# A change to a kernel

A Trainium2 kernel in raw Bass. Each change is traced through the code before it is run; then its result is given, and at the end why.

## The inputs

The reference program's inputs, by name, type and shape:

~~~text
L0_attn_x: float32 [8, 512, 128]
L0_attn_proj_mat: float32 [8, 128]
L0_attn_Wq: float32 [128, 128]
L0_attn_bq: float32 [128]
L0_attn_Wk: float32 [128, 128]
L0_attn_bk: float32 [128]
L0_attn_Wv: float32 [128, 128]
L0_attn_bv: float32 [128]
L0_attn_Wo: float32 [128, 128]
L0_attn_bo: float32 [128]
L0_ffn_W1: float32 [8, 128, 512]
L0_ffn_b1: float32 [8, 512]
L0_ffn_W2: float32 [8, 512, 128]
L0_ffn_b2: float32 [8, 128]
L0_ffn_Wr: float32 [128, 8]
L0_ffn_br: float32 [8]
~~~

## The kernel

This version passes the check below. Parts that the changes do not touch are left out, as marked.

~~~python
import math
from contextlib import ExitStack
import concourse.bass as bass
from concourse import mybir
F32 = mybir.dt.float32
U32 = mybir.dt.uint32
BF16 = mybir.dt.bfloat16
F16 = mybir.dt.float16
ALU = mybir.AluOpType
ACT = mybir.ActivationFunctionType
AX = mybir.AxisListType
P = 128
BATCH, LEN = 8, 512
LT = LEN // P
# ... lines 15 to 18 left out
PADH = P // G
FEAT = 128
SPL = 3
PADW = PADH + DH
STK = SPL * SPL * DH
EXP, HID, HT = 8, 512, 4
UC = 1024
UNITS = 2 * HG * G * LEN // UC
# ... lines 27 to 29 left out
KV_LAST = [5, 5, 6, 7, 8, 9, 10, 11]
N_WLOADS = 12
N_SETUP = 8
POOL_SQ = (1, 3, 4, 6, 8, 10, 12)
TURN = 1.0 / (2.0 * math.pi * math.sqrt(DH))
MAGIC = 12582912.0
TWO_PI = 6.2831850051879883
EPS = 1e-5
KV_SCALE = 1.0 / FEAT
MAGIC_LAST = 0.5 - 1.0 / 256
TOPK = 2
ROWS = BATCH * LEN
REGION = ROWS + P
XW = P + 3
N_TILES = 72
RUN = 71
UNROLL = 8
RING_X = UNROLL
QUAD = UNROLL // 2
AHEAD = 2
SEND_LAG = 3
# ... lines 51 to 56 stand in the diff
ADDS_ON_DVE = (0, 1, 2, 3, 5, 19, 20, 27, 28, 29, 30, 31, 32, 33, 34)
SENDS_AT = 27
SUMS_ON_PE = (4, 6, 7)
LAST_CUT = 3
def slot(phase, u):
    return (UNITS * phase + u) % RING
def before(u, pool):
    return sum((x in POOL_SQ) == pool for x in range(u))
def build(nc, x, proj, Wq, bq, Wk, bk, Wv, bv, Wo, bo, W1, b1, W2, b2, Wr, br,
          c_ident, c_negi, c_mask, c_iota, c_base, c_tile, c_tri, c_tok, c_pad, out):
    parts_dram = nc.dram_tensor("parts_dram", [BATCH, 2, SPL, P, LEN], BF16).ap()
    routed_dram = nc.dram_tensor("routed_dram", [(EXP + 1) * REGION, XW], F32).ap()
    expert_dram = nc.dram_tensor("expert_dram", [TOPK * ROWS + N_TILES * P, P], F32).ap()
    x_rows = x.rearrange("b (p t) d -> b p t d", t=LT)
    out_rows = out.rearrange("b (p t) d -> b p t d", t=LT)
    ctx = ExitStack()
    with ctx:
        def sb(name, shape, dt=F32):
# ... lines 75 to 108 left out
        xr_T = sb("xr_T", [P, LEN])
# ... lines 110 to 112 left out
        pick_no = sb("pick_no", [P, LT, TOPK])
        hot = sb("hot", [P, TOPK, LT, EXP])
        picks = sb("picks", [P, LT * EXP], F16)
        slot_m = sb("slot_m", [P, LT, EXP])
        slot_k = sb("slot_k", [P, TOPK, LT, EXP])
        slots = sb("slots", [P, TOPK, LT], U32)
        b1_raw = sb("b1_raw", [EXP * HT, P])
        b1_s = sb("b1_s", [P, EXP * HT])
# ... lines 121 to 126 left out
        xT = sb("xT", [P, LEN])
        qk_f = sb("qk_f", [P, 2, LEN])
        parts = sb("parts", [P, 2, SPL, LEN], BF16)
        stk = sb("stk", [STK, 2, HG, G, LEN], BF16)
        experts = sb("experts", [P, EXP, WROW])
        n_sel = SPL * G * STK
        sel = experts[:, 0, 0:n_sel // 2].bitcast(BF16).rearrange("p (i g r) -> p i g r", i=SPL, g=G)
        v_pad = sb("v_pad", [P, LT, G, HG * PADW])
        turns = sb("turns", [P, 2, UC], F16)
        feats = sb("feats", [P, HALF, 2, UC])
        kvT = sb("kvT", [P, 2, FEAT])
        c_sum = sb("c_sum", [P, 1])
        kv_c = sb("kv_c", [P, P])
        kv_pad = sb("kv_pad", [P, 2, G, HG * PADW])
        outT = sb("outT", [P, LEN])
        y = sb("y", [P, LT, P])
        stats = sb("stats", [P, LT, 6])
        mv = sb("mv", [P, LT, 2])
        rstd = sb("rstd", [P, LT])
        shift = sb("shift", [P, LT])
        fflat = feats[:, :, :, :].rearrange("p a b c -> p (a b c)")
        free_at = [0]
        def take(n):
# ... lines 150 to 156 stand in the diff
        hidT = take(2 * HID).rearrange("p (r n) -> p r n", r=2)
        first_pick = take(UNROLL).rearrange("p (r n) -> p r n", r=UNROLL)
        spare = take(UNROLL).rearrange("p (r n) -> p r n", r=UNROLL)
        gap = take(UNROLL).rearrange("p (r n) -> p r n", r=UNROLL)
        gate = take(UNROLL).rearrange("p (r n) -> p r n", r=UNROLL)
# ... lines 162 to 168 stand in the diff
            table_at[0] += n
            return tflat[:, table_at[0] - n:table_at[0]]
        ended = cut(EARLY_TILES * EXP).rearrange("p (i e) -> p i e", i=EARLY_TILES)
        tiles_f = cut(8 * EXP).rearrange("p (k e) -> p k e", k=8)
        e_f, start_f, row_f = (cut(EARLY_TILES) for _ in range(3))
        e_w, spare_f = (cut(N_TILES) for _ in range(2))
        tree = cut(EARLY_TILES * 4).rearrange("p (i k) -> p i k", i=EARLY_TILES)
        tab_row, tab_e = (cut(N_TILES).bitcast(U32) for _ in range(2))
        cnt, full, cum_a, cum_b, used, whole, gain, first_at = (tiles_f[:, k, :] for k in range(8))
        bias_part = (xT[:, :], x_in[:, :, :].rearrange("p t d -> p (t d)"))
        y_back = fflat[:, 0:BATCH * TOPK * LEN].rearrange("p (r k t d) -> p r k t d", r=BATCH, k=TOPK, t=LT)
        stats_f = take(BATCH * LT * 6).rearrange("p (r t n) -> p r t n", r=BATCH, t=LT)
        mv_f = take(BATCH * LT * 2).rearrange("p (r t n) -> p r t n", r=BATCH, t=LT)
        rstd_f = take(BATCH * LT).rearrange("p (r t) -> p r t", r=BATCH)
        shift_f = take(BATCH * LT).rearrange("p (r t) -> p r t", r=BATCH)
        ang = ctx.enter_context(nc.psum_tensor("ang", [P, 3, UC], F32))
        misc = ctx.enter_context(nc.psum_tensor("misc", [P, 2, 512], F32))
        banks = [ang[:, i // 2, (i % 2) * 512:(i % 2) * 512 + 512] for i in range(6)] + \
                [misc[:, i, :] for i in range(2)]
        raw_bank = banks[4:6]
        sel_out = ang[:, 1:3, :].rearrange("p s (g n) -> p (s g) n", n=LEN)
        xT_bank, h_bank, y_bank = banks[0:2], banks[2:4], banks[4:6]
        s = {n: sem(n) for n in (
# ... lines 192 to 198 left out
            "slotk_ok", "slots_ok", "scattered", "pads_at", "pads_in", "rt", "tab_ok",
            "et", "et_half", "w1_in", "w2_in", "b1_in", "b2_in", "b1_mm", "b1_ok", "bp_mm", "bp_ev", "b2_mm", "b2_ok", "gap_ok", "gate_ok", "xbg_ok",
            "xT_t", "xT_e", "h_t", "h_e", "y_t", "y_e", "w_ok", "xb_v", "xb_p", "pick1", "pick2", "y_at_ok",
# ... lines 202 to 206 left out
        x_in_sem = [sem(f"x_tile_in{r}") for r in range(RING_X)]
# ... lines 208 to 210 left out
        def wait(eng, name, per, b, off):
            sm = s[name] if isinstance(name, str) else name
            if isinstance(b, int):
                if per * b + off > 0:
                    eng.wait_ge(sm, per * b + off)
            else:
                eng.wait_ge(sm, b * per + off)
# ... lines 218 to 220 left out
                eng.sem_inc(s["held"], 1)
# ... lines 222 to 227 left out
        def back(i, r, n):
            return (i, r - n) if r >= n else (i - 1, r - n + UNROLL)
        def dense(pads):
            return pads.rearrange("p n (a w) -> p n a w", a=HG)[:, :, :, 0:DH]
        tile8 = [P, LT, EXP]
        def sum_parts(n):
            return (slice(0, LAST_CUT), slice(LAST_CUT, LT)) if n == BATCH - 1 else (slice(0, LT),)
        def sum_at(n, part):
            bank = banks[SUMS_ON_PE.index(n) + (part.start > 0)]
            return bank[:, part.start * P:part.stop * P]
        def summed_rows(n, t):
            if n not in SUMS_ON_PE:
                return y_back[:, n, 0, t, :]
            bank = banks[SUMS_ON_PE.index(n) + (n == BATCH - 1 and t >= LAST_CUT)]
            return bank[:, t * P:(t + 1) * P]
        def over(v, shape):
            return v.broadcast_to(shape)
        def tile_steps(steps):
            for n in range(RUN + SEND_LAG):
                steps(n, *divmod(n, UNROLL))
        def entries(engine, table, i, most):
# ... lines 249 to 254 stand in the diff
        def split(eng, b, side):
            wait(eng, "kq"[side] + "_ev", 1, b, 1)
            f = qk_f[:, side, :]
            p = parts[:, side, :, :]
            n = 3 * side
            eng.tensor_tensor(f, f, p[:, 0, :], ALU.subtract).then_inc(s["split"], 1)
            hold(eng, "split", 6, b, n + 1)
            eng.tensor_copy(p[:, 1, :], f).then_inc(s["split"], 1)
            wait(eng, "split", 6, b, n + 2)
            eng.tensor_tensor(p[:, 2, :], f, p[:, 1, :], ALU.subtract).then_inc(s["split"], 1)
        def add_bo(eng, b):
            eng.wait_ge(s["xload"], 16 * BATCH)
            eng.wait_ge(s["late_in"], 16 * 3)
            xb = x_all[:, b * LT:(b + 1) * LT, :]
            eng.tensor_tensor(xb, xb, over(bo_bc[:, :].unsqueeze(1), [P, LT, P]), ALU.add).then_inc(s["bo_ok"], 1)
        @block.sync
        def _(sp):
            sp.dma_start(w_raw[:, 0, :], Wk).then_inc(s["k_in"], 16)
            sp.dma_start(w_raw[:, 1, :], Wq).then_inc(s["qv_in"], 16)
            sp.dma_start(pr[:, 0, :], proj.unsqueeze(0).broadcast_to([SPL * SPL, DH, FEAT])).then_inc(s["proj_in"], 16)
            sp.dma_start(w_raw[:, 2, :], Wv).then_inc(s["qv_in"], 16)
# ... lines 276 to 278 left out
            ):
                sp.dma_start(dst, src).then_inc(s["late_in"], 16)
            def stack(b):
                def write(side):
                    hold(sp, "split", 6, b, 3 * side + 3)
                    dst = parts_dram[b, side].rearrange("i r n -> r i n")
                    sp.dma_start(dst, parts[:, side, :, :]).then_inc(s["parts_out"], 16)
                    hold(sp, "parts_out", 32, b, 16 * side + 16)
                def read(side, hg):
                    hold(sp, "angles", UNITS, b, HALF * side + 2 * hg + 2 - UNITS)
                    rows = parts_dram[b, side].rearrange("i (d h) n -> (i d) (h n)", d=DH)
                    src = rows[:, hg * G * LEN:(hg + 1) * G * LEN]
                    for j in range(SPL):
                        sp.dma_start(stk[j * SPL * DH:(j + 1) * SPL * DH, side, hg, :, :].rearrange("p g n -> p (g n)"),
# ... lines 293 to 295 left out
                    for hg in range(HG):
                        if b or side or hg:
                            read(side, hg)
            def load_x(b):
                hold(sp, "xT_mm", 1, b, 0)
                sp.dma_start(x_in[:, :, :], x_rows[b]).then_inc(s["xin_in"], 16)
            load_x(1)
            stack(0)
            for t in range(BATCH):
                sp.dma_start(x_all[:, t * LT:(t + 1) * LT, :], x_rows[t]).then_inc(s["xload"], 16)
            sp.dma_start(wr_s[:, :], Wr).then_inc(s["wload"], 16)
            sp.dma_start(br_bc[:, :], br.partition_broadcast(P)).then_inc(s["wload"], 16)
            for dst, src in ((iota[:, :], c_iota.partition_broadcast(P)), (base[:, :], c_base.partition_broadcast(P)),
                             (base_0[:, :], c_base.partition_broadcast(P)), (tile_no[:, :], c_tile.partition_broadcast(P)),
                             (tri[:, :], c_tri), (pad_rows[:, :], c_pad)):
                sp.dma_start(dst, src).then_inc(s["wload"], 16)
            own = c_tok.rearrange("(q t) s c -> s q t c", t=LT)
            for q in range(LT):
                sp.dma_start(rows_s[q * P // LT:(q + 1) * P // LT, :, P:P + 2], own[q]).then_inc(s["wload"], 16)
            def load_second(lo, hi):
                for x_e in range(lo, hi):
                    sp.dma_start(experts[:, x_e, AT_W2:AT_B2].rearrange("p (j d) -> p j d", j=HT),
                                 W2[x_e].rearrange("(j p) d -> p j d", p=P)).then_inc(s["w2_in"], 16)
            def load_first(lo, hi):
                sp.dma_start(experts[:, lo:hi, 0:HID], W1[lo:hi].rearrange("e d h -> d e h")).then_inc(s["w1_in"], 16)
            for b in range(1, BATCH - 1):
                load_x(b + 1)
                stack(b)
                if b <= 3:
                    load_second(3 * (b - 1), min(3 * b, EXP))
                else:
                    load_first(3 * (b - 4), min(3 * (b - 3), EXP))
                if b == 3:
                    sp.dma_start(experts[:, :, AT_B2:AT_B1], b2.unsqueeze(0).broadcast_to([P, EXP, P]))\
                        .then_inc(s["b2_in"], 16)
            stack(BATCH - 1)
            sp.dma_start(routed_dram[EXP * REGION:EXP * REGION + P, :], pad_rows[:, :]).then_inc(s["pads_in"], 16)
            sp.wait_ge(s["tab_ok"], 2)
            rows = entries(mybir.EngineType.SP, tab_row, 0, (EXP + 1) * REGION - P)
            sp.wait_ge(s["scattered"], 16 * TOPK * LT * EARLY_BATCHES)
            sp.wait_ge(s["out_mm"], HG * (BATCH - 1) + HG // 2)
            def load_tile(i, r, row):
                if i:
                    hold(sp, "xT_t", UNROLL, i, r + 1 - RING_X)
                    hold(sp, "y_at_ok", TOPK, i, r // QUAD + 1 - TOPK)
                    added(sp, UNROLL * i + r - RING_X)
                sp.dma_start(xg[:, r, :], routed_dram[bass.ds(row, P), :]).then_inc(x_in_sem[r], 16)
            for r in range(UNROLL):
                load_tile(0, r, rows[r])
            for i in range(1, N_TILES // UNROLL):
                if i == EARLY_TILES // UNROLL:
                    sp.wait_ge(s["pads_at"], 1)
                    ends = nc.values_load_multi_w_load_instructions(
                        ends_u[0:1, :], engines=[mybir.EngineType.SP], min_val=0, max_val=EXP * REGION - P)[1]
                    for end in ends:
                        sp.dma_start(routed_dram[bass.ds(end, P), :], pad_rows[:, :]).then_inc(s["pads_in"], 16)
                    sp.wait_ge(s["tab_ok"], 4)
                    sp.wait_ge(s["scattered"], 16 * TOPK * TILES)
                    sp.wait_ge(s["pads_in"], 16 * (EXP + 1))
                rows = entries(mybir.EngineType.SP, tab_row, i, (EXP + 1) * REGION - P)
                for r in range(UNROLL):
                    load_tile(i, r, rows[r])
            for r in range(UNROLL):
                sp.wait_ge(y_sem[r], 16 * ((RUN - r + UNROLL - 1) // UNROLL))
            back = expert_dram[0:TOPK * ROWS, :].rearrange("(k b p t) d -> b k p t d", k=TOPK, t=LT, p=P)
            for n in range(BATCH):
                for k in range(TOPK):
                    sp.dma_start(y_back[:, n, k, :, :], back[n, k]).then_inc(y_in_sem[n], 16)
            for n in range(BATCH):
                sp.wait_ge(s["fin_ok"], n + 1)
                if n == BATCH - 1:
                    sp.wait_ge(s["last_ok"], 1)
                sp.dma_start(out_rows[n], y_back[:, n, 1, :, :]).then_inc(s["stored"], 16)
            sp.wait_ge(s["stored"], 16 * BATCH)
        @block.tensor
        def _(pe):
# ... lines 372 to 375 left out
            def x_T(b, *free):
# ... lines 377 to 379 left out
                for t in range(LT):
                    mm = pe.transpose(misc[:, 0, t * P:(t + 1) * P], x_in[:, t, :], ident[:, :])
                mm.then_inc(s["xT_mm"], 1)
# ... lines 383 to 387 left out
            def v_product(b, bank, *free):
                wait(pe, *free)
                for t in range(LT):
                    mm = pe.matmul(misc[:, bank, t * P:(t + 1) * P], xT[:, t * P:(t + 1) * P], wT[:, 2, :],
                                   start=True, stop=True)
                mm.then_inc(s["v_mm"], 1)
            x_T(0)
            pe.wait_ge(s["qv_in"], 32)
            for i in (1, 2):
                mm = pe.transpose(raw_bank[1][:, (i - 1) * P:i * P], w_raw[:, i, :], ident[:, :])
            mm.then_inc(s["raw_T"], 1)
# ... lines 399 to 401 left out
            def wo_turn():
# ... lines 403 to 406 left out
                pe.transpose(misc[:, 0, P:P + EXP * HT], b1_raw[:, :], ident[0:EXP * HT, 0:EXP * HT])\
                    .then_inc(s["raw_T"], 1)
            def first_heads(i):
# ... lines 410 to 415 left out
                for g in range(G):
                    mm = pe.matmul(banks[2 + g][0:STK, :], sel[:, i, g, :], parts[:, 0, i, :],
                                   start=(i == 0), stop=(i == SPL - 1), skip_group_check=True)
                if i == SPL - 1:
                    mm.then_inc(s["sel_mm"], 1)
            def angles(b, ph, u):
# ... lines 422 to 430 left out
                if side == 0:
                    for t in range(2):
                        for g in range(G):
                            at = (t * G + g) * FEAT
                            tok = (2 * half + t) * P
                            mm = pe.matmul(a[:, at:at + FEAT], stk[:, 0, hg, g, tok:tok + P], proj_stk[:, :],
                                           start=(g == 0), stop=False, skip_group_check=True)
                else:
                    for t in range(2):
                        mm = pe.matmul(a[:, t * 512:(t + 1) * 512], proj_stk[:, :],
                                       stk[:, 1, hg, 2 * half + t, :], start=True, stop=False,
                                       skip_group_check=True)
                mm.then_inc(s["angles"], 1)
            def reduce_turns(b, ph, u):
                wait(pe, "rounded", UNITS, b, u + 1)
                for t in range(2):
                    mm = pe.matmul(ang[:, slot(ph, u), t * 512:(t + 1) * 512], negi[:, :],
                                   turns[:, u % 2, t * 512:(t + 1) * 512], start=False, stop=True,
                                   skip_group_check=True)
                mm.then_inc(s["reduced"], 1)
# ... lines 451 to 453 left out
            def kv_product(b, u, *free):
# ... lines 455 to 459 left out
                for t in range(2):
                    for g in range(G):
                        at = (t * G + g) * FEAT
                        mm = pe.matmul(misc[32 * g:32 * g + 32, 0, 0:2 * FEAT].rearrange("p (a m) -> p a m", a=2),
# ... lines 464 to 467 left out
                mm.then_inc(s["kvT_mm"], 1)
            def kv_turn(b):
# ... lines 470 to 473 left out
                for t in range(LT):
                    mm = pe.matmul(o[:, P:2 * P], minus_2[:, :], dense(v_pad[:, t, :, :]),
                                   start=False, stop=(t == LT - 1), skip_group_check=True)
                mm.then_inc(s["kv_mm"], 1)
# ... lines 478 to 481 left out
            def out_product(b, hg, a, *free):
# ... lines 483 to 490 left out
                for g in range(G):
                    mm = pe.matmul(misc[32 * g:32 * g + 32, 1, :], kv_pad[:, a, g, hg * PADH:(hg + 1) * PADH],
                                   feats[:, 2 * hg + g // 2, a, (g % 2) * LEN:(g % 2 + 1) * LEN],
                                   start=(hg == 0 and a == 0), stop=(hg == HG - 1 and a == 1),
                                   skip_group_check=True)
                if a == 1:
                    mm.then_inc(s["out_mm"], 1)
            def wo_product(b):
                wait(pe, "out_ev", 1, b, 1)
                for t in range(LT):
                    mm = pe.matmul(misc[:, 1, t * P:(t + 1) * P], outT[:, t * P:(t + 1) * P], woT[:, :],
                                   start=True, stop=True)
                mm.then_inc(s["wo_mm"], 1)
            def rows_T(b, *free):
                wait(pe, "xn_ok", 1, b, 1)
                wait(pe, *free)
                for t in range(LT):
                    mm = pe.transpose(misc[:, 1, t * P:(t + 1) * P], rows_s[:, t, 0:P], ident[:, :])
                mm.then_inc(s["xr_mm"], 1)
            def logits(b, *free):
                wait(pe, "xr_ev", 1, b, 1)
                wait(pe, *free)
                for t in range(LT):
                    mm = pe.matmul(misc[:, 1, t * EXP:(t + 1) * EXP], xr_T[:, t * P:(t + 1) * P], wr_s[:, :],
                                   start=True, stop=True)
                mm.then_inc(s["lg_mm"], 1)
            def ranks(b, *free):
                wait(pe, "picked", 1, b, 1)
                wait(pe, *free)
                o = misc[:, 1, :]
                n = LT * EXP
                pe.matmul(o[:, 0:n], tri[:, :], picks[:, :], start=True, stop=False, skip_group_check=True)
                for t in range(1, LT):
                    pe.matmul(o[:, t * EXP:n], ones_b[:, :], picks[:, 0:n - t * EXP],
                              start=False, stop=False, skip_group_check=True)
                for t in range(LT):
                    mm = pe.matmul(o[:, n:n + EXP], ones_b[:, :], picks[:, t * EXP:(t + 1) * EXP],
                                   start=False, stop=(t == LT - 1), skip_group_check=True)
                mm.then_inc(s["rk_mm"], 1)
            def bias_partial(h, *free):
                pe.wait_ge(s["w2_in"], 16 * EXP)
                pe.wait_ge(s["b1_ok"], 1)
                wait(pe, *free)
                for x_e in range(h * BIAS_E, (h + 1) * BIAS_E):
                    at = (x_e % BIAS_E) * P
                    for j in range(HT):
                        b1_col = b1_s[:, x_e * HT + j:x_e * HT + j + 1]
                        mm = pe.matmul(misc[32 * j:32 * j + 32, 0, at:at + P], b1_col.broadcast_to([P, 32]),
                                       experts[:, x_e, AT_W2 + j * P:AT_W2 + (j + 1) * P],
                                       start=True, stop=True, skip_group_check=True)
                mm.then_inc(s["bp_mm"], 1)
            def bias_final(h, *free):
                pe.wait_ge(s["bp_ev"], h + 1)
                wait(pe, *free)
                pe.matmul(misc[:, 1, :], part_32[:, :].broadcast_to([P, P]), bias_part[h], start=True, stop=True)\
                    .then_inc(s["b2_mm"], 1)
            def body(b, ph):
                first = isinstance(b, int) and b == 0
                last = isinstance(b, int) and b == BATCH - 1
                for u in range(UNITS):
                    angles(b, ph, u)
                    if not (first and u == 0):
                        reduce_turns(b, ph, u - 1)
                    if u == 0 and not first:
                        out_product(b - 1, 2, 0)
                    if last and u == 0:
                        bias_partial(0, "v_ev", 1, b, 1)
                    if u == 1 and not last:
                        x_T(b + 1, *(("q_ev", 1, b, 1) if first else ("v_ev", 1, b, 1)))
                    if first and u == 3:
# ... lines 561 to 590 left out
                        out_product(b, 0, 1)
                    if u == 14:
                        c_product(b)
                        out_product(b, 1, 0)
                    if u == 15:
                        out_product(b, 1, 1)
                        if not last:
                            v_product(b + 1, 0, "c_ev", 1, b, 1)
            first_heads(0)
            v_product(0, 1, "k_ev", 0, 0, 1)
            first_heads(1)
            first_heads(2)
            pe.wait_ge(s["setup"], N_SETUP)
            sequences(body)
            e = BATCH
            def x_turn(i, r):
                wait(pe, x_in_sem[r % RING_X], 16, i, 16 * (r // RING_X) + 16)
                wait(pe, "xT_e", UNROLL, i, r - 1)
# ... lines 609 to 635 stand in the diff
                    rows_T(e - 1, "y_ok", 1, e, 0)
                if n == 14:
                    logits(e - 1, "xr_ev", 1, e, 0)
# ... lines 639 to 647 stand in the diff
            x_turn(0, 0)
            x_turn(0, 1)
            out_product(e - 1, 3, 0)
            out_product(e - 1, 3, 1)
            tile_steps(steps)
            pe.wait_ge(s["xT_e"], RUN)
            pe.wait_ge(s["h_e"], RUN)
            for n in SUMS_ON_PE:
                pe.wait_ge(y_in_sem[n], 32)
                for part in sum_parts(n):
                    for k in range(TOPK):
                        mm = pe.matmul(sum_at(n, part), ident[:, :],
                                       y_back[:, n, k, part, :].rearrange("p t d -> p (t d)"),
                                       start=(k == 0), stop=(k == TOPK - 1))
                mm.then_inc(s["sum_mm"], 1)
        @block.scalar
        def _(act):
            def out_evac(b):
# ... lines 666 to 687 left out
            def rows_evac(b):
                wait(act, "xr_mm", 1, b, 1)
                act.activation(xr_T[:, :], misc[:, 1, :], ACT.Copy).then_inc(s["xr_ev"], 1)
            first_e = []
            def bias_evac(h):
                act.wait_ge(s["bp_mm"], h + 1)
                act.wait_ge(s["v_mm"], BATCH)
                act.activation(bias_part[h], misc[:, 0, :], ACT.Copy).then_inc(s["bp_ev"], 1)
            def normalize(b):
                wait(act, "ln_shift", 1, b, 1)
                wait(act, "scattered", 16 * TOPK * LT, b, 0)
# ... lines 699 to 704 left out
            for dst, src in ((bqk[0:1, :], bk.unsqueeze(0)), (bqk[1:2, :], bq.unsqueeze(0))):
# ... lines 706 to 715 left out
            for half in range(2):
                at = slice(half * LEN // 2, (half + 1) * LEN // 2)
                act.activation(stk[:, 0, 0, :, at], sel_out[0:STK, :, at], ACT.Copy).then_inc(s["sel_ev"], 1)
            def body(b, ph):
                first = isinstance(b, int) and b == 0
                last = isinstance(b, int) and b == BATCH - 1
                for u in range(UNITS):
                    if last and u in (1, 3):
                        bias_evac(u // 2)
                    if last and u == 14:
                        act.wait_ge(s["tab_ok"], 2)
                        first_e.extend(entries(mybir.EngineType.Activation, tab_e, 0, EXP - 1))
                    if u == 3 and not first:
                        out_evac(b - 1)
                    if u == 7 and not first:
                        normalize(b - 1)
                    if u in (6, 7) and not last:
                        proj_evac(b + 1, u - 6, 1)
                    if u == 8 and not first:
                        rows_evac(b - 1)
# ... lines 736 to 750 stand in the diff
                wait(act, "y_e", UNROLL, i, (q - 1) * QUAD)
                act.activation(gate[:, at, :], gap[:, at, :], ACT.Sigmoid, scale=2.0).then_inc(s["gate_ok"], 1)
                wait(act, "gate_ok", TOPK, i, q + 1)
            def scale_input(i, r):
                if r % QUAD == 0:
                    gates(i, r // QUAD)
                added(act, UNROLL * i + r)
                x_b = xb[:, r % W_RING, :]
                act.activation(x_b, x_b, ACT.Copy, scale=gate[:, r, :]).then_inc(s["xbg_ok"], 1)
            now_e = [first_e]
            def steps(n, i, r):
                if n and r == 0 and n < RUN:
                    if n == EARLY_TILES:
                        act.wait_ge(s["tab_ok"], 4)
                    now_e[0] = entries(mybir.EngineType.Activation, tab_e, i, EXP - 1)
                if n == 1:
                    out_evac(BATCH - 1)
                if n == 8:
                    normalize(BATCH - 1)
# ... lines 770 to 776 stand in the diff
            def final_norm(n):
                act.wait_ge(s["fin_shift"], n + 1)
                for t in range(LAST_CUT if n == BATCH - 1 else 0, LT):
                    ins = act.activation(y_back[:, n, 1, t, :], summed_rows(n, t), ACT.Identity,
                                         bias=shift_f[:, n, t:t + 1], scale=rstd_f[:, n, t:t + 1])
                ins.then_inc(s["fin_ok"], 1)
            for n in range(BATCH):
                final_norm(n)
        @block.vector
        def _(dve):
            dve.memset(zero_t[:, :], 0.0).then_inc(s["consts"], 1)
            dve.memset(minus_2[:, :], -2.0)
            dve.memset(minus_half[:, :], -0.5)
            dve.memset(eps_t[:, :], EPS)
            dve.memset(ones_b[:, :], 1.0)
            dve.memset(half_t[:, :], -0.5)
            dve.memset(part_32[:, :], 1.0 / 32)
            def x_evac(b):
                wait(dve, "xT_mm", 1, b, 1)
# ... lines 796 to 802 left out
            heads = ident[:, :].rearrange("p (d h) -> p h d", d=DH)[:, 0:G, :].unsqueeze(2)
            for i in range(SPL):
                rows = sel[:, i, :, :].rearrange("p g (j r) -> p g j r", j=SPL)[:, :, :, i * DH:(i + 1) * DH]
                ins = dve.tensor_copy(rows, over(heads, [P, G, SPL, DH]))
# ... lines 807 to 834 left out
            assert n_set[0] == N_SETUP
# ... lines 836 to 889 left out
            def take_logits(b):
                wait(dve, "lg_mm", 1, b, 1)
                dve.tensor_tensor(lg[:, :, :], misc[:, 1, 0:LT * EXP].rearrange("p (t e) -> p t e", e=EXP),
                                  over(br_bc[:, :].unsqueeze(1), tile8), ALU.add).then_inc(s["lg_ok"], 1)
# ... lines 894 to 904 left out
            def take_ranks(b):
                wait(dve, "rk_mm", 1, b, 1)
                wait(dve, "based", 1, b, 0)
                dve.tensor_tensor(slot_m[:, :, :], misc[:, 1, 0:n_picks].rearrange("p (t e) -> p t e", e=EXP),
                                  over(base[:, :].unsqueeze(1), tile8), ALU.add).then_inc(s["slot_ok"], 1)
# ... lines 910 to 917 left out
            def residual(b):
# ... lines 919 to 921 left out
                xb = x_all[:, b * LT:(b + 1) * LT, :] if isinstance(b, int) else x_all[:, bass.ds(b * LT, LT), :]
                dve.tensor_tensor(y[:, :, :], misc[:, 1, :].rearrange("p (t d) -> p t d", t=LT), xb, ALU.add)\
                    .then_inc(s["y_ok"], 1)
            def wo_evac():
                dve.wait_ge(s["raw_T"], 3)
                b1_T = misc[:, 0, P:P + EXP * HT]
                dve.tensor_copy(b1_s[:, :], b1_T)
                dve.tensor_scalar(experts[:, :, AT_B1:WROW], b1_T.rearrange("p (e j) -> p e j", e=EXP), -1.0, None,
                                  ALU.mult).then_inc(s["b1_ok"], 1)
                dve.tensor_copy(woT[:, :], misc[:, 0, 0:P]).then_inc(s["raw_ev"], 1)
            def bias_add(h):
                dve.wait_ge(s["b2_mm"], h + 1)
                dve.wait_ge(s["b2_in"], 16)
                b2_h = experts[:, h * BIAS_E:(h + 1) * BIAS_E, AT_B2:AT_B1]
# ... lines 936 to 942 left out
            late_n = N_TILES - EARLY_TILES
# ... lines 944 to 951 left out
            def ended_by(n, ends):
                cube = [P, n, EXP]
                rchain(dve.tensor_tensor(ended[:, 0:n, :], over(tile_no[:, 0:n].unsqueeze(2), cube),
                                         over(ends.unsqueeze(1), cube), ALU.is_ge))
            def begun(n, steps):
                cube = [P, n, EXP]
                rchain(dve.tensor_reduce(e_f[:, 0:n], ended[:, 0:n, :], AX.X, ALU.add))
                rchain(dve.tensor_tensor(ended[:, 0:n, :], ended[:, 0:n, :], over(steps.unsqueeze(1), cube), ALU.mult))
                rchain(dve.tensor_reduce(start_f[:, 0:n], ended[:, 0:n, :], AX.X, ALU.add))
            def late_counts():
                dve.wait_ge(s["tab_ok"], 2)
# ... lines 963 to 974 left out
            def late_table():
# ... lines 976 to 983 left out
                rchain(dve.tensor_scalar(e_w[:, EARLY_TILES:N_TILES], e_l, float(EXP - 1), None, ALU.min))
                dve.tensor_copy(tab_row[:, EARLY_TILES:N_TILES], r_l).then_inc(s["tab_ok"], 1)
                dve.tensor_copy(tab_e[:, EARLY_TILES:N_TILES], e_w[:, EARLY_TILES:N_TILES]).then_inc(s["tab_ok"], 1)
# ... lines 987 to 1019 left out
                        v_evac(0, 1)
                    if first and u == 3:
                        wo_evac()
                    if first and u in (13, 15):
                        add_bo(dve, (u - 13) // 2)
                    if u == 12:
                        kv_evac(b)
                    if u == 15 and not last:
                        v_evac(b + 1, 0)
            sequences(body)
            e = BATCH
            square(e, -2)
            square(e, -1)
            LAST_PIECES = ((1, residual), (2, statistics), (3, moments), (15, take_logits), (16, largest), (17, which),
                           (23, take_ranks), (24, move_base), (26, slot_numbers))
            LATE_TABLE = ((27, late_counts), (29, late_ends), (31, late_starts), (32, late_table))
            def x_evac_tile(i, r):
                wait(dve, "xT_t", UNROLL, i, r + 1)
                wait(dve, "h_t", UNROLL, i, r - 1)
# ... lines 1039 to 1049 stand in the diff
                now = 2 * QUAD * i + q * QUAD
                cols = (lambda v: v[:, now:now + QUAD].unsqueeze(2)) if isinstance(now, int) \
                    else (lambda v: v[:, bass.ds(now, QUAD)].unsqueeze(2))
                for r in range(q * QUAD, (q + 1) * QUAD):
                    wait(dve, x_in_sem[r], 16, i, 16)
                    wait(dve, y_sem[r], 16, i, 0)
                dve.tensor_tensor(first_pick[:, at, :], xg[:, at, P:P + 1], cols(e_w), ALU.is_equal)
                dve.scalar_tensor_tensor(out=spare[:, at, :], in0=xg[:, at, P:P + 1], scalar=0.0, in1=cols(spare_f),
                                         op0=ALU.is_lt, op1=ALU.mult).then_inc(s["pick1"], 1)
                wait(dve, "pick1", TOPK, i, q + 1)
                dve.scalar_tensor_tensor(out=gap[:, at, :], in0=first_pick[:, at, :], scalar=-0.5,
                                         in1=xg[:, at, P + 2:XW], op0=ALU.add, op1=ALU.mult).then_inc(s["gap_ok"], 1)
                wait(dve, "gap_ok", TOPK, i, q + 1)
                dve.scalar_tensor_tensor(out=first_pick[:, at, :], in0=first_pick[:, at, :], scalar=-float(ROWS),
                                         in1=xg[:, at, P + 1:P + 2], op0=ALU.mult, op1=ALU.add)\
                    .then_inc(s["pick2"], 1)
                wait(dve, "pick2", TOPK, i, q + 1)
                dve.tensor_tensor(y_at[:, at, :], first_pick[:, at, :], spare[:, at, :], ALU.add)\
                    .then_inc(s["y_at_ok"], 1)
            def output(i, r):
                wait(dve, "y_t", UNROLL, i, r + 1)
                wait(dve, "xbg_ok", UNROLL, i, r + 1)
                wait(dve, y_sem[r], 16, i, 0)
                dve.scalar_tensor_tensor(out=y_row[:, r, :], in0=y_bank[r % 2][:, 0:P], scalar=gate[:, r, :],
                                         in1=xb[:, r % W_RING, :], op0=ALU.mult, op1=ALU.add)\
                    .then_inc(s["y_e"], 1)
            def add_input(i, r):
# ... lines 1077 to 1083 stand in the diff
                    relu(i, r)
                if 1 <= n <= RUN:
                    output(*back(i, r, 1))
                if n + 1 in ADDS_ON_DVE:
                    add_input(*divmod(n + 1, UNROLL))
                for step, piece in LAST_PIECES:
                    if n == step:
                        piece(e - 1)
                for step, piece in LATE_TABLE:
                    if n == step:
                        piece()
                if n + 2 < RUN:
                    x_evac_tile(*divmod(n + 2, UNROLL))
                if r == AHEAD and n < RUN:
                    targets(i, 1)
                if r == AHEAD + QUAD and n + QUAD < RUN:
                    targets(i + 1, 0)
            targets(0, 0)
# ... lines 1102 to 1129 left out
        def _(pool):
# ... lines 1131 to 1161 left out
            def early_ends():
                n, cube = EARLY_TILES, [P, EARLY_TILES, EXP]
                pool.tensor_scalar(used, cum_a, -float(n), 0.0, ALU.add, ALU.max)
                chain(pool.tensor_tensor(ended[:, :, :], over(tile_no[:, 0:n].unsqueeze(2), cube),
                                         over(cum_a.unsqueeze(1), cube), ALU.subtract))
# ... lines 1167 to 1169 left out
                chain(pool.tensor_tensor(ended[:, :, :], ended[:, :, :], over(full.unsqueeze(1), cube), ALU.mult))
            def halved(dst):
# ... lines 1172 to 1175 left out
                chain(pool.tensor_tensor(dst.unsqueeze(2), tree[:, :, 0:1], tree[:, :, 1:2], ALU.add))
# ... lines 1177 to 1182 left out
            def early_table():
                n = EARLY_TILES
# ... lines 1185 to 1187 left out
                pool.tensor_copy(tab_e[:, 0:n], e_f)
# ... lines 1189 to 1191 left out
                pool.tensor_copy(tab_row[:, 0:n], row_f).then_inc(s["tab_ok"], 2)
# ... lines 1193 to 1216 left out
            def chosen(b):
                hold(pool, "idx_ok", 1, b, 1)
                pool.tensor_copy(pick_no[:, :, :], idx8[:, :, 0:TOPK]).then_inc(s["no_ok"], 1)
                wait(pool, "no_ok", 1, b, 1)
                for k in range(TOPK):
                    ins = pool.tensor_tensor(hot[:, k, :, :], over(iota[:, :].unsqueeze(1), tile8),
                                             over(pick_no[:, :, k:k + 1], tile8), ALU.subtract)
# ... lines 1224 to 1230 left out
                pool.tensor_copy(rows_s[:, :, P:P + 1], pick_no[:, :, 0:1])
                pool.tensor_scalar(rows_s[:, :, P + 1:P + 2], rows_s[:, :, P + 1:P + 2], float(LEN), None, ALU.add)\
                    .then_inc(s["meta"], 1)
            def slots_of_picks(b):
                wait(pool, "slot_ok", 1, b, 1)
                for k in range(TOPK):
                    ins = pool.tensor_tensor(slot_k[:, k, :, :], hot[:, k, :, :], slot_m[:, :, :], ALU.mult)
                ins.then_inc(s["slotk_ok"], 1)
            def send_rows(b, k, tiles=range(LT)):
                hold(pool, "slots_ok", 1, b, 1)
                hold(pool, "meta", 1, b, 1)
                for t in tiles:
                    pool.indirect_dma_start(routed_dram, bass.IndirectOffsetOnAxis(slots[:, k, t:t + 1], 0),
                                            rows_s[:, t, :], None).then_inc(s["scattered"], 16)
            sequences(body)
            square(BATCH, -2)
            square(BATCH, -1)
            def add_input(i, r):
# ... lines 1249 to 1255 stand in the diff
                    rsqrt(1, BATCH - 1, 0)
                if n == 19:
                    chosen(BATCH - 1)
                if n == 25:
                    slots_of_picks(BATCH - 1)
                if SENDS_AT <= n < SENDS_AT + TOPK * LT:
                    send_rows(BATCH - 1, (n - SENDS_AT) // LT, ((n - SENDS_AT) % LT,))
                if n < RUN and n not in ADDS_ON_DVE:
                    add_input(i, r)
                if n >= SEND_LAG:
                    j, q = back(i, r, SEND_LAG)
                    hold(pool, "y_e", UNROLL, j, q + 1)
                    hold(pool, "y_at_ok", TOPK, j, q // QUAD + 1)
                    pool.indirect_dma_start(expert_dram, bass.IndirectOffsetOnAxis(y_at[:, q, :], 0),
                                            y_row[:, q, :], None).then_inc(y_sem[q], 16)
            tile_steps(steps)
            def scale_and_shift(n):
                pool.wait_ge(s["fin_aggr"], n + 1)
# ... lines 1274 to 1284 left out
def constants():
# ... lines 1286 to 1291 left out
    tok[:, :, 1] = ROWS - LEN + np.arange(LT) * P + np.arange(P)[:, None]
    pad = np.zeros((P, XW), np.float32)
    pad[:, P] = -1.0
    pad[:, P + 1] = TOPK * ROWS + np.arange(P)
# ... lines 1296 to 1298 left out
def kernel(**inputs):
# ... lines 1300 to 1307 left out
    for name, a in every:
        arrays[name] = a
        args.append(nc.dram_tensor(name, a.shape, _mybir.dt.from_np(a.dtype), kind="ExternalInput").ap())
    args.append(nc.dram_tensor("out", (BATCH, LEN, P), F32, kind="ExternalOutput").ap())
# ... lines 1312 to 1314 left out
~~~

## The check

Each version is built for the chip and then run in the instruction-level simulator with its race detector on. The run must end, and the outputs must be finite and agree with the reference within bounds. A version can fail by a data race, a semaphore race, a deadlock, NaN or inf, wrong values, a read of memory that it has not written, or a refusal by the build. The simulator fills memory that was never written with NaN and refuses most reads of bytes that still belong to an earlier tile. The race detector takes semaphore waits and drains, with what follows from them, as order. Queue order serves between TensorE's matmuls and transposes, except in the row-tile case below; on another engine it does not order a compute instruction's write after an earlier compute instruction's read, whatever the distance. It also counts as data races, when nothing orders them, two engines on one PSUM bank and 32-partition quadrant, reads included; two matmuls from different row tiles of one tiling mode into one bank and quadrant; and two Pool instructions in which different Q7 cores both read or both write the same 16 partitions, the cores being counted from each operand's start partition. A wait on an engine's compute instruction covers its earlier compute instructions. Most reads of SBUF or PSUM bytes last written under another tensor's name are refused, padding included.

## Change 1, to the kernel above

~~~diff
--- before.py
+++ after.py
@@ -51,6 +51,7 @@
 AT_W2, AT_B2, AT_B1 = HID, 2 * HID, 2 * HID + P
 WROW = AT_B1 + HT
 W_RING = 4
+BROW = WROW - AT_B2
 EARLY_TILES = 40
 EARLY_BATCHES = 6
 BIAS_E = EXP // 2
@@ -150,7 +151,7 @@
             free_at[0] += n
             return fflat[:, free_at[0] - n:free_at[0]]
         fflat_early = HALF // 2 * 2 * UC
-        w_now = take(W_RING * WROW).rearrange("p (r n) -> p r n", r=W_RING)
+        b_now = take(W_RING * BROW).rearrange("p (r n) -> p r n", r=W_RING)
         xg = take(RING_X * XW).rearrange("p (r n) -> p r n", r=RING_X)
         xb = take(W_RING * P).rearrange("p (r n) -> p r n", r=W_RING)
         xgT = take(2 * P).rearrange("p (r n) -> p r n", r=2)
@@ -162,7 +163,7 @@
         y_at = take(UNROLL).rearrange("p (r n) -> p r n", r=UNROLL).bitcast(U32)
         assert free_at[0] <= fflat_early
         y_row = take(UNROLL * P).rearrange("p (r n) -> p r n", r=UNROLL)
-        assert free_at[0] >= BATCH * TOPK * LEN
+        take(max(0, BATCH * TOPK * LEN - free_at[0]))
         tflat = qk_f[:, :, :].rearrange("p s n -> p (s n)")
         table_at = [0]
         def cut(n):
@@ -249,6 +250,11 @@
             cols = table[0:1, i * UNROLL:(i + 1) * UNROLL] if isinstance(i, int) \
                 else table[0:1, bass.ds(i * UNROLL, UNROLL)]
             return nc.values_load_multi_w_load_instructions(cols, engines=[engine], min_val=0, max_val=most)[1]
+        def entry(engine, n):
+            return nc.values_load_multi_w_load_instructions(tab_e[0:1, n:n + 1], engines=[engine], min_val=0,
+                                                            max_val=EXP - 1)[1][0]
+        def expert(x_e):
+            return experts[:, bass.ds(x_e, 1), :].rearrange("p a n -> p (a n)")
         def sequences(body):
             for b in range(BATCH):
                 body(b, b % RING)
@@ -609,27 +615,26 @@
                 if i == 0 and r < 2:
                     pe.wait_ge(s["sines"], UNITS * BATCH - 1)
                 pe.transpose(xT_bank[r % 2][:, 0:P], xg[:, r % RING_X, 0:P], ident[:, :]).then_inc(s["xT_t"], 1)
-            def first_layer(i, r):
+            def first_layer(i, r, x_e):
                 wait(pe, "xT_e", UNROLL, i, r + 1)
-                wait(pe, "w_ok", UNROLL, i, r + 1)
                 wait(pe, "h_e", UNROLL, i, r - 1)
                 if i == 0 and r < 2:
                     pe.wait_ge(s["sines"], UNITS * BATCH)
                 for j in range(HT):
-                    mm = pe.matmul(h_bank[r % 2][:, j * P:(j + 1) * P], w_now[:, r % W_RING, j * P:(j + 1) * P],
+                    mm = pe.matmul(h_bank[r % 2][:, j * P:(j + 1) * P], expert(x_e)[:, j * P:(j + 1) * P],
                                    xgT[:, r % 2, :], start=True, stop=True)
                 mm.then_inc(s["h_t"], 1)
-            def second_layer(i, r):
+            def second_layer(i, r, x_e):
                 wait(pe, "h_e", UNROLL, i, r + 1)
                 wait(pe, "y_e", UNROLL, i, r - 1)
                 for j in range(HT):
                     mm = pe.matmul(y_bank[r % 2][:, 0:P], hidT[:, r % 2, j * P:(j + 1) * P],
-                                   w_now[:, r % W_RING, AT_W2 + j * P:AT_W2 + (j + 1) * P],
+                                   expert(x_e)[:, AT_W2 + j * P:AT_W2 + (j + 1) * P],
                                    start=(j == 0), stop=(j == HT - 1))
                 mm.then_inc(s["y_t"], 1)
             def steps(n, i, r):
                 if n < RUN:
-                    first_layer(i, r)
+                    first_layer(i, r, of_tile[n])
                 if n == 0:
                     wo_product(e - 1)
                 if n == 11:
@@ -639,9 +644,16 @@
                 if n == 22:
                     ranks(e - 1, "lg_ok", 1, e, 0)
                 if 1 <= n <= RUN:
-                    second_layer(*back(i, r, 1))
+                    second_layer(*back(i, r, 1), of_tile[n - 1])
                 if n + 2 < RUN:
                     x_turn(i, r + 2)
+                if n + 1 < RUN:
+                    if n + 1 == EARLY_TILES:
+                        pe.wait_ge(s["tab_ok"], 4)
+                    of_tile.append(entry(mybir.EngineType.PE, n + 1))
+            pe.wait_ge(s["tab_ok"], 2)
+            pe.wait_ge(s["w1_in"], 48)
+            of_tile = [entry(mybir.EngineType.PE, 0)]
             reduce_turns(e, e % RING, -1)
             out_product(e - 1, 2, 0)
             out_product(e - 1, 2, 1)
@@ -736,15 +748,12 @@
                     sines(b, ph, u)
             sequences(body)
             act.activation(warm[:, :], zero_t[:, :], ACT.Sigmoid)
-            act.wait_ge(s["w1_in"], 48)
             act.wait_ge(s["b2_ok"], 2)
             act.wait_ge(s["tab_ok"], 2)
             act.wait_ge(s["out_mm"], HG * (BATCH - 1) + HG // 2)
-            def weights(i, r, x_e):
+            def biases(i, r, x_e):
                 wait(act, "y_e", UNROLL, i, r + 1 - W_RING)
-                act.activation(w_now[:, r % W_RING, :],
-                               experts[:, bass.ds(x_e, 1), :].rearrange("p a n -> p (a n)"), ACT.Copy)\
-                    .then_inc(s["w_ok"], 1)
+                act.activation(b_now[:, r % W_RING, :], expert(x_e)[:, AT_B2:WROW], ACT.Copy).then_inc(s["w_ok"], 1)
             def gates(i, q):
                 at = slice(q * QUAD, (q + 1) * QUAD)
                 wait(act, "gap_ok", TOPK, i, q + 1)
@@ -770,7 +779,7 @@
                 if n == 12:
                     rows_evac(BATCH - 1)
                 if n < RUN:
-                    weights(i, r, now_e[0][r])
+                    biases(i, r, now_e[0][r])
                 if 1 <= n <= RUN:
                     scale_input(*back(i, r, 1))
             tile_steps(steps)
@@ -1039,11 +1048,12 @@
                 dve.tensor_copy(xgT[:, r % 2, :], xT_bank[r % 2][:, 0:P]).then_inc(s["xT_e"], 1)
             def relu(i, r):
                 wait(dve, "h_t", UNROLL, i, r + 1)
+                wait(dve, "w_ok", UNROLL, i, r + 1)
                 wait(dve, "y_t", UNROLL, i, r - 1)
                 cube = [P, HT, P]
                 dve.tensor_tensor(hidT[:, r % 2, :].rearrange("p (j n) -> p j n", j=HT),
                                   h_bank[r % 2].rearrange("p (j n) -> p j n", j=HT),
-                                  over(w_now[:, r % W_RING, AT_B1:WROW].unsqueeze(2), cube), ALU.max)\
+                                  over(b_now[:, r % W_RING, P:BROW].unsqueeze(2), cube), ALU.max)\
                     .then_inc(s["h_e"], 1)
             def targets(i, q):
                 at = slice(q * QUAD, (q + 1) * QUAD)
@@ -1077,7 +1087,7 @@
                 wait(dve, x_in_sem[r % RING_X], 16, i, 16)
                 wait(dve, "w_ok", UNROLL, i, r + 1)
                 wait(dve, "y_e", UNROLL, i, r + 1 - W_RING)
-                dve.tensor_tensor(xb[:, r % W_RING, :], xg[:, r % RING_X, 0:P], w_now[:, r % W_RING, AT_B2:AT_B1],
+                dve.tensor_tensor(xb[:, r % W_RING, :], xg[:, r % RING_X, 0:P], b_now[:, r % W_RING, 0:P],
                                   ALU.add).then_inc(s["xb_v"], 1)
             def steps(n, i, r):
                 if n < RUN:
@@ -1249,7 +1259,7 @@
                 wait(pool, x_in_sem[r % RING_X], 16, i, 16)
                 wait(pool, "w_ok", UNROLL, i, r + 1)
                 wait(pool, "y_e", UNROLL, i, r + 1 - W_RING)
-                pool.tensor_tensor(xb[:, r % W_RING, :], xg[:, r % RING_X, 0:P], w_now[:, r % W_RING, AT_B2:AT_B1],
+                pool.tensor_tensor(xb[:, r % W_RING, :], xg[:, r % RING_X, 0:P], b_now[:, r % W_RING, 0:P],
                                    ALU.add).then_inc(s["xb_p"], 1)
             def steps(n, i, r):
                 if n == 5:
~~~

### Trace

1. The diff in order.
   - `BROW = WROW - AT_B2`.
   - `w_now` becomes `b_now` (4 slots of `BROW`), so the later `take` buffers move down.
   - The closing assert on the layout becomes a padding `take`.
   - New helpers are `entry` (one column of `tab_e` into a register) and `expert` (one row of `experts`).
   - PE: `first_layer` and `second_layer` read `experts` at a register offset. The `w_ok` wait goes. `of_tile`, waits on `tab_ok` (2, later 4) and a wait on `w1_in` arrive.
   - ACT: `weights` becomes `biases`, and the `w1_in` wait goes.
   - DVE: `relu` gains a `w_ok` wait. `relu` and both `add_input` copies read `b_now`.

2. Layout. AT_B2 is 1024, AT_B1 1152, WROW 1156, so BROW is 132. In `b_now`, b2 is columns 0:128 and -b1 is 128:132, matching `0:P` and `P:BROW`. Columns of `fflat`:
   - `b_now` 0:528
   - `xg` 528:1576
   - `xb` to 2088
   - `xgT` to 2344
   - `hidT` to 3368
   - five 8-column buffers to 3408
   - `y_row` to 4432

   `take(max(0, 8192 - 4432))` brings `free_at` to 8192, which is where `y_back` ends, so `stats_f` begins at 8192. UNITS is 16, since the bodies run u to 15. Taking HALF as 8, `fflat` has 16384 columns and nothing overflows.

3. Does the shift expose `feats` values still being read? Columns below 8192 are `feats[:, 0..3]`, which `out_product` reads for hg 0 and 1. ACT waits `out_mm` at `HG * (BATCH - 1) + HG // 2` before the first `b_now` write, and SP waits the same before filling `xg`. The DVE writes to `xb`, `xgT` and `y_at` come after `x_in_sem`, hence after that wait. `y_row` once ran past 8192 and now lies wholly in the released half. `stats_f` at 8192 lies in `feats[4]`, read by `out_product(e-1, 2, ...)`. PE issues that before the tiles, and DVE has long since waited on later PE increments (`y_t`). No early overwrite remains.

4. Does `y_back` overwrite live data? SP waits every `y_sem[r]` for all 71 scatters. Each scatter follows `y_e`, which follows `y_t`, `xbg_ok` and, in DVE order, `relu` with its `w_ok` wait. So the last `b_now`, `hidT` and `xb` accesses come earlier.

5. Removed on ACT: `act.wait_ge(s["w1_in"], 48)`. ACT now reads only `expert(x_e)[:, AT_B2:WROW]`. The b2 columns come by DMA under `b2_in`, and DVE waits that before raising `b2_ok`. The b1 columns are written by DVE in `wo_evac`, earlier than `bias_add`. `act.wait_ge(s["b2_ok"], 2)` covers both, so W1 arrival does not matter to ACT.

6. Who orders PE's reads of `experts`? W1: three `load_first` calls (0:3, 3:6, 6:8) raise `w1_in` to exactly 48, and PE waits 48. W2: eight DMAs raise `w2_in` to 128, and PE waited `16 * EXP` inside `bias_partial` in the last body. `sel` aliases expert 0's first columns, but it was used by `first_heads` at the start and then replaced by the W1 load of the same tensor. Both operands hold fully landed data.

7. PE's `entry` reads. For n = 0, `pe.wait_ge(s["tab_ok"], 2)` precedes it. Pool copies `tab_e` and then increments by 2 on the later `tab_row` copy, so one wait covers both. At the end of step 39, PE waits for 4 before loading entry 40. DVE's `late_table` adds 1 with `tab_row` and 1 with `tab_e`, so 4 includes both. The increments from 2 to 4 come after DVE itself waited for 2, so no rival increment can satisfy the wait. Indexing: `of_tile` starts with entry 0 and step n appends n+1 up to 70. Step 71 uses `of_tile[70]` for `second_layer`, and steps 72 and 73 use none.

8. Can the new PE waits deadlock? The first stands before the last `reduce_turns`. ACT already waits `tab_ok` for 2 at u = 14 of the last body, before sines 14 and 15. Pool's table therefore cannot need those sines, and the final reduction only feeds sine 15. SP issues the `w1_in` loads in its b = 4 to 6 trips, before `stack(7)`. At step 39, `late_table` sits in DVE step 32, which needs PE only through about step 34, and `ranks` was issued at PE step 22. The wait is satisfiable.

9. The moved `w_ok`. Slot reuse for n = 0..3 needs no wait (`r + 1 - W_RING` is at most 0). For n = 4, ACT waits `y_e` 1. `output(0)` runs on DVE after `relu(0)` read slot 0, and behind `xbg_ok`, which follows the input add. For n = 40 it is `y_e` 37, for n = 70 `y_e` 67. Is there a cycle through `relu`? DVE `relu(n)` needs `w_ok` n+1, which needs `output(n-4)`, done in DVE step n-3. ACT's `scale_input(n-2)`, ahead of `biases(n)`, needs an add: DVE did its own in step n-3, and Pool's waits `x_in_sem`, `w_ok` n-1 and older `y_e`. At step 12, `rows_evac` needs PE's `rows_T` from step 11, which needs ACT's step 8 `normalize`. None of these goes back to `relu(12)`.

10. Did PE's `w_ok` wait protect PSUM? `first_layer` writes banks 2 and 3, and for tiles 0 and 1 it still waits `sines` at `UNITS * BATCH`, so ACT has finished with `ang`. Later tiles wait `h_e` at n-1. `y_bank` follows those same waits and `y_e`. The bank order stands without it.

11. Operand rules. `expert(x_e)[:, j*P:(j+1)*P]` is a [128, 128] FP32 SBUF operand with partitions in dim 0, stationary in layer one and moving in layer two. The Trainium skill says TensorE reads both from SBUF. On a register-held start address it notes that its alignment goes unchecked, and offsets of x_e·1156·4 bytes are multiples of 4. The Trainium skill does not say whether an FP32 matmul may take its stationary operand at a register offset. ACT reads with the same indexing. At most about three entries are live on PE. `relu` keeps one PSUM and one SBUF input.

12. Values: Copy of FP32 was an identity, and the same `tab_e` entry selects the same row, so results should match.

13. Weighing. No fault appears. The riskiest new access is PE's direct register-offset read of W1 and W2, closed by `pe.wait_ge(s["w1_in"], 48)` and the earlier `w2_in` wait. Its index is closed by the two `tab_ok` waits. The residual risk is a build refusal of the dynamic matmul operand. The forecast is a pass.

Verdict before the run: it passes the check (chance of passing: 80 in 100).

### Result

The version was refused by the build.

~~~text
AssertionError: a register-held lhsT / LDWEIGHTS address is not supported with float32 operands
  line 664, in _: tile_steps(steps)
  line 248, in tile_steps: steps(n, *divmod(n, UNROLL))
  line 637, in steps: first_layer(i, r, of_tile[n])
  line 624, in first_layer: mm = pe.matmul(h_bank[r % 2][:, j * P:(j + 1) * P], expert(x_e)[:, j * P:(j + 1) * P],
~~~

## Trying a fix

The message refuses a register-held `lhsT` address with float32 operands, at line 624 in `first_layer`, reached at line 637 from `steps`. There `expert(x_e)[:, j * P:(j + 1) * P]` is the stationary operand. `expert` slices `experts`, an F32 tile, with `bass.ds(x_e, 1)`, and `x_e` is a register loaded by `entry`. The change set this off by replacing the fixed slot `w_now[:, r % W_RING, ...]`. `second_layer` has the fixed `hidT` as stationary operand and the register-held slice as moving operand, so this message does not name it. A repair that keeps float32 and the places of both operands has to give layer one a fixed W1 address. Swapping its operands would put tokens on the partitions of `h_bank`, against `relu` and `second_layer`. Copying only W1 into a ring keeps the direct W2 read, brings back the `w1_in` wait on ACT, and needs the `w_ok` wait on PE again.

~~~diff
--- before.py
+++ after.py
@@ -152,4 +152,5 @@
             return fflat[:, free_at[0] - n:free_at[0]]
         fflat_early = HALF // 2 * 2 * UC
+        w1_now = take(W_RING * HID).rearrange("p (r n) -> p r n", r=W_RING)
         b_now = take(W_RING * BROW).rearrange("p (r n) -> p r n", r=W_RING)
         xg = take(RING_X * XW).rearrange("p (r n) -> p r n", r=RING_X)
@@ -616,11 +617,12 @@
                     pe.wait_ge(s["sines"], UNITS * BATCH - 1)
                 pe.transpose(xT_bank[r % 2][:, 0:P], xg[:, r % RING_X, 0:P], ident[:, :]).then_inc(s["xT_t"], 1)
-            def first_layer(i, r, x_e):
+            def first_layer(i, r):
                 wait(pe, "xT_e", UNROLL, i, r + 1)
+                wait(pe, "w_ok", UNROLL, i, r + 1)
                 wait(pe, "h_e", UNROLL, i, r - 1)
                 if i == 0 and r < 2:
                     pe.wait_ge(s["sines"], UNITS * BATCH)
                 for j in range(HT):
-                    mm = pe.matmul(h_bank[r % 2][:, j * P:(j + 1) * P], expert(x_e)[:, j * P:(j + 1) * P],
+                    mm = pe.matmul(h_bank[r % 2][:, j * P:(j + 1) * P], w1_now[:, r % W_RING, j * P:(j + 1) * P],
                                    xgT[:, r % 2, :], start=True, stop=True)
                 mm.then_inc(s["h_t"], 1)
@@ -635,5 +637,5 @@
             def steps(n, i, r):
                 if n < RUN:
-                    first_layer(i, r, of_tile[n])
+                    first_layer(i, r)
                 if n == 0:
                     wo_product(e - 1)
@@ -749,4 +751,5 @@
             sequences(body)
             act.activation(warm[:, :], zero_t[:, :], ACT.Sigmoid)
+            act.wait_ge(s["w1_in"], 48)
             act.wait_ge(s["b2_ok"], 2)
             act.wait_ge(s["tab_ok"], 2)
@@ -754,4 +757,5 @@
             def biases(i, r, x_e):
                 wait(act, "y_e", UNROLL, i, r + 1 - W_RING)
+                act.activation(w1_now[:, r % W_RING, :], expert(x_e)[:, 0:HID], ACT.Copy)
                 act.activation(b_now[:, r % W_RING, :], expert(x_e)[:, AT_B2:WROW], ACT.Copy).then_inc(s["w_ok"], 1)
             def gates(i, q):
~~~

Every stationary operand of the tile phase now has a fixed address. One `w_ok` increment, on the later ACT copy, covers both copies; `y_e` at n-3 covers the last PE read of a slot. The ring adds 2048 columns: `y_at` ends at 5456 and `y_row` at 6480, both below 8192. The wait order is that of the passing kernel. The risks left are the register-held moving operand of `second_layer`, not yet reached by the build, and 71 PE register loads kept in `of_tile`. Chance of passing: 77 in 100.

The patched version passed the check.

The pass confirms that the build accepts the fixed `w1_now` operand and the register-held float32 moving one; the patched version was not run on a chip. The patch cures the fault for the check, but gives up the direct W1 read: ACT copies 512 + 132 columns per tile. "The wait order is that of the passing kernel" is false: PE keeps its `tab_ok` and `w1_in` waits and `relu` its `w_ok` wait.

## Why change 1 failed

The rule is the builder's, and it concerns the stationary operand of a float32 matmul: its start may not be held in a register. Before the change, ACT took the register-indexed read and left the chosen row in a static slot of `w_now`, from which PE read both layers.

On a chip. The build refuses this version, so no program exists and nothing reaches a chip.

The trace in hindsight. Step 11 went wrong. It reached the right operand, "stationary in layer one and moving in layer two", and set against the open question of a register offset only the 4-byte alignment and the remark that ACT "reads with the same indexing". An activation input says nothing about a PE stationary operand, so legality was assumed.

The printed code gave a hint: before the change, no printed PE matmul took a register-held operand, and the kernel made a 1156-column ACT copy per tile to keep `w_now` static. That is a hint, not proof.

Step 13 named a build refusal of the dynamic operand as the residual risk, yet the pass stood at 80. Its "No fault appears" was false, and its worry was half right: the patched version keeps the register-held W2 operand and passes. The layout sum in step 2 (4432, padded to 8192) and the `y_e` counts 37 and 67 in step 9 hold up on recount.

To carry over. When a change replaces a static copy by a register-indexed matmul operand, check each argument position and its dtype separately: here the builder refuses a register-held FP32 stationary operand, while the patched version keeps a register-held FP32 moving one and passes.
